# A change to a kernel

A Trainium2 kernel in Tile for eight cores. Each change is traced through the code before it is run; then its result is given, and at the end why.

## The inputs

From the reference program:

~~~python
kernel_name = 'mk_sandwich_d1_jaxref_r4_0dc602'
_drawn_inputs = setup_float32
def setup_float32(seed: int=0):
    np.random.seed(seed)
    _w = jnp.asarray
    def _L0_attn_setup():
        import jax, jax.numpy as jnp
        import numpy as np
        D_MODEL = 256
        NUM_HEADS = 16
        D_K = D_MODEL // NUM_HEADS
        B, S = (4, 512)
        key = jax.random.key(0)
        k1, k2, k3 = jax.random.split(key, 3)
        x = jax.random.normal(k1, (B, S, D_MODEL), dtype=jnp.float32)
        w_qkv = jax.random.normal(k2, (3, NUM_HEADS, D_K, D_MODEL), dtype=jnp.float32) / np.sqrt(D_MODEL)
        w_o = jax.random.normal(k3, (D_MODEL, D_MODEL), dtype=jnp.float32) / np.sqrt(D_MODEL)
        return {'x': x, 'w_qkv': w_qkv, 'w_o': w_o}
    _L0_attn_in = _L0_attn_setup()
    def _L0_ffn_setup():
        import jax, jax.numpy as jnp
        import numpy as np
        D_MODEL, D_FF, RANK = (256, 1024, 64)
        B, S = (4, 1024)
        key = jax.random.key(0)
        ks = jax.random.split(key, 7)
        return {'x': jax.random.normal(ks[0], (B, S, D_MODEL), dtype=jnp.float32), 'U1': jax.random.normal(ks[1], (D_MODEL, RANK), dtype=jnp.float32) * 0.02, 'V1': jax.random.normal(ks[2], (RANK, D_FF), dtype=jnp.float32) * 0.02, 'b1': jnp.zeros((D_FF,), dtype=jnp.float32), 'U2': jax.random.normal(ks[3], (D_FF, RANK), dtype=jnp.float32) * 0.02, 'V2': jax.random.normal(ks[4], (RANK, D_MODEL), dtype=jnp.float32) * 0.02, 'b2': jnp.zeros((D_MODEL,), dtype=jnp.float32)}
    _L0_ffn_in = _L0_ffn_setup()
    _d = {'L0_attn_x': _L0_attn_in['x'], 'L0_attn_w_qkv': _L0_attn_in['w_qkv'], 'L0_attn_w_o': _L0_attn_in['w_o'], 'L0_ffn_U1': _L0_ffn_in['U1'], 'L0_ffn_V1': _L0_ffn_in['V1'], 'L0_ffn_b1': _L0_ffn_in['b1'], 'L0_ffn_U2': _L0_ffn_in['U2'], 'L0_ffn_V2': _L0_ffn_in['V2'], 'L0_ffn_b2': _L0_ffn_in['b2']}
    _x0 = _d['L0_attn_x']
    _d['L0_attn_x'] = jax.random.normal(jax.random.fold_in(jax.random.key(0), 1), (8, 1024, 256), dtype=_x0.dtype)
    del _x0
    return _d
def setup_float32(seed=0):
    import zlib
    import numpy as np
    out = dict(_drawn_inputs(seed))
    spreads = {'L0_ffn_b1': (0.0, 0.1), 'L0_ffn_b2': (0.0, 0.1)}
    factors = {'L0_ffn_U1': 3.59, 'L0_ffn_V1': 3.605}
    for name, (base, spread) in spreads.items():
        noise = np.random.default_rng([zlib.crc32(name.encode()), seed]).standard_normal(out[name].shape)
        drawn = base * np.exp(spread * noise) if base else spread * noise
        out[name] = jnp.asarray(drawn.astype(out[name].dtype))
    for name, factor in factors.items():
        out[name] = (out[name] * factor).astype(out[name].dtype)
    return out
def setup_inputs():
    return {k: jnp.asarray(v).astype(jnp.bfloat16) for k, v in setup_float32(0).items()}
~~~

## The kernel

This version passes the check below.

~~~python
from contextlib import ExitStack
from concourse import mybir
from concourse.libnrt import ArmIdentity
from concourse.kernels.custom_comms.operand import get_peer_info
import concourse.bass as bass
from concourse.masks import make_identity
FP = mybir.dt.float32
BF = mybir.dt.bfloat16
AF = mybir.ActivationFunctionType
ALU = mybir.AluOpType
EPS = 1e-5
NCH = 4
CW = 256
def input_shard_spec():
    return {"L0_attn_x": (("core_a", "core_b", "hbm"), None, None)}
def kernel(tc, ins, outs):
    nc = tc.nc
    out = outs[0]
    x_d = ins["L0_attn_x"][0].rearrange("(c t p) m -> c p t m", c=NCH, p=128)
    wqkv_d = ins["L0_attn_w_qkv"].rearrange("q h k m -> (q h k) m").rearrange("(r p) m -> p r m", p=128)
    with tc.sbuf_pool(name="const", bufs=1) as cp, \
         tc.sbuf_pool(name="work", bufs=2) as wp, \
         tc.sbuf_pool(name="ptp", bufs=8) as ptp, \
         tc.psum_pool(name="scp", bufs=3) as scp, \
         tc.psum_pool(name="avp", bufs=1) as avp, \
         tc.psum_pool(name="msp", bufs=1) as msp:
        def ms(dt=FP):
            t = msp.tile([128, 512], FP, name="ms")
            return t[:] if dt == FP else t[:, 0:256].bitcast(dt)
        xs = [cp.tile([128, 2, 256], BF, name=f"x{c}") for c in range(NCH)]
        wq_sb = cp.tile([128, 6, 256], BF, name="wq_sb")
        wo_sb = cp.tile([128, 2, 256], BF, name="wo_sb")
        u1 = cp.tile([128, 2, 64], BF, name="u1")
        v1 = cp.tile([65, 1024], BF, name="v1")
        u2 = cp.tile([128, 8, 64], BF, name="u2")
        v2 = cp.tile([65, 256], BF, name="v2")
        nc.sync.dma_start(out=xs[0][:], in_=x_d[0])
        nc.scalar.dma_start(out=wq_sb[:], in_=wqkv_d)
        for c in range(1, NCH):
            nc.sync.dma_start(out=xs[c][:], in_=x_d[c])
        nc.sync.dma_start(out=wo_sb[:], in_=ins["L0_attn_w_o"].rearrange("(r p) d -> p r d", p=128))
        nc.sync.dma_start(out=u1[:], in_=ins["L0_ffn_U1"].rearrange("(c p) r -> p c r", p=128))
        nc.sync.dma_start(out=v1[0:64, :], in_=ins["L0_ffn_V1"][:, :])
        nc.sync.dma_start(out=v1[64:65, :], in_=ins["L0_ffn_b1"][:].unsqueeze(0))
        nc.sync.dma_start(out=u2[:], in_=ins["L0_ffn_U2"].rearrange("(c p) r -> p c r", p=128))
        nc.sync.dma_start(out=v2[0:64, :], in_=ins["L0_ffn_V2"][:, :])
        nc.sync.dma_start(out=v2[64:65, :], in_=ins["L0_ffn_b2"][:].unsqueeze(0))
        warm = cp.tile([128, 512], BF, name="warm")
        ident = cp.tile([128, 128], BF, name="ident")
        nhalf = cp.tile([128, 2], FP, name="nhalf")
        par = cp.tile([128, 2], FP, name="par")
        wT = cp.tile([128, 3, 2, 256], BF, name="wT")
        woT = cp.tile([128, 2, 256], BF, name="woT")
        va = cp.tile([128, 8, 16, 17], BF, name="va")
        xT = [cp.tile([128, 2, CW], BF, name=f"xT{c}") for c in range(NCH)]
        qs = [cp.tile([128, 2, CW], BF, name=f"qs{c}") for c in range(NCH)]
        qp2 = [cp.tile([128, 2, 8, CW], BF, name=f"qp{c}") for c in range(2)]
        qp = [qp2[c % 2] for c in range(NCH)]
        kT = [cp.tile([128, 2, CW], BF, name=f"kT{c}") for c in range(NCH)]
        x1 = [cp.tile([128, 2, 256], FP, name=f"x1_{c}") for c in range(NCH)]
        nmr = [cp.tile([128, 2], FP, name=f"nmr{c}") for c in range(5)]
        res = [cp.tile([128, 2, 256], BF, name=f"res{c}") for c in range(5)]
        pT1 = [cp.tile([65, CW], BF, name=f"pT1_{c}") for c in range(5)]
        qf = [cp.tile([65, CW], BF, name=f"qf_{c}") for c in range(5)]
        every = [cp.tile([128, 8, 512 if c < 3 else 256], BF, name=f"ev{c}") for c in range(5)]
        def stats(src, tag):
            k = len(src)
            st = wp.tile([128, 2, 6], FP, name="st" + tag)
            mv = wp.tile([128, 2, 2], FP, name="mv" + tag)
            ve = wp.tile([128, 2], FP, name="ve" + tag)
            rs = wp.tile([128, 2], FP, name="rs" + tag)
            for t in range(k):
                nc.vector.bn_stats(st[:, t, :], src[t])
            for t in range(k):
                nc.vector.bn_aggr(mv[:, t, :], st[:, t, :])
            nc.vector.tensor_scalar(ve[:, 0:k], mv[:, 0:k, 1], EPS, None, op0=ALU.add)
            nc.gpsimd.tensor_tensor(rs[:, 0:k], ve[:, 0:k], nhalf[:, 0:k], op=ALU.pow)
            return mv, rs
        def ln_T(src, dst, tag):
            k = len(src)
            mv, rs = stats(src, tag)
            yield 2
            xn = wp.tile([128, 2, 256], BF, name="xn" + tag)
            for t in range(k):
                nc.vector.tensor_scalar(xn[:, t, :], src[t], mv[:, t, 0:1], rs[:, t:t + 1],
                                        op0=ALU.subtract, op1=ALU.mult)
            yield 1
            to_T([xn[:, t, :] for t in range(k)], dst)
            yield 2
        def to_T(src, dst):
            k = len(src)
            ps = ms(BF)[:, 0:256 * k].rearrange("p (a q) -> p a q", a=2)
            for mc in range(2):
                for t in range(k):
                    nc.tensor.transpose(ps[:, mc, t * 128:(t + 1) * 128], src[t][:, mc * 128:(mc + 1) * 128], ident[:])
            nc.vector.tensor_copy(dst, ps)
        def wtrans(i):
            ps = scp.tile([128, 2, 1024], BF, name="sc")
            for r in range(2):
                for mc in range(2):
                    nc.tensor.transpose(ps[:, 0, mc * 256 + r * 128:mc * 256 + r * 128 + 128],
                                        wq_sb[:, 2 * i + r, mc * 128:(mc + 1) * 128], ident[:])
            dst = wT[:, i, :, :].rearrange("p c d -> p (c d)")
            (nc.vector.tensor_copy if i == 2 else nc.scalar.copy)(dst, ps[:, 0, 0:512])
        def pad_op(eng, c, s_, b, T):
            eng.tensor_scalar(qp[c][32 * s_:32 * s_ + 32, T, 2 * s_ + b, :], qs[c][32 * s_:32 * s_ + 32, T, :],
                              par[32 * s_:32 * s_ + 32, b:b + 1], None, op0=ALU.mult)
        def prep(c):
            yield from ln_T([xs[c][:, t, :] for t in range(2)], xT[c], "a")
            big = scp.tile([128, 2, 2, CW], FP, name="sc")
            for qk, dst in ((0, qs[c]), (1, kT[c])):
                for T in range(2):
                    for mc in range(2):
                        nc.tensor.matmul(big[:, qk, T, :], lhsT=wT[:, qk, mc, T * 128:(T + 1) * 128],
                                         rhs=xT[c][:, mc, :], start=(mc == 0), stop=(mc == 1))
                if c == 0 and qk == 1:
                    for T in range(2):
                        nc.scalar.copy(dst[:, T, :], big[:, qk, T, :])
                elif c == 0:
                    nc.vector.tensor_copy(dst[:, 0, :], big[:, qk, 0, :])
                    nc.scalar.copy(dst[:, 1, :], big[:, qk, 1, :])
                else:
                    nc.vector.tensor_copy(dst[:], big[:, qk, :, :])
                yield 1
                if qk == 0:
                    while c >= 2 and now[0] + 2 < last_S[2 * c - 3]:
                        yield 1
                    if c == 0:
                        for s_ in range(4):
                            for b in range(2):
                                pad_op(nc.vector, c, s_, b, 0)
                    elif c == 1:
                        for s_ in range(4):
                            for b in range(2):
                                pad_op(nc.vector, c, s_, b, slice(0, 2))
                    else:
                        for h in range(8):
                            nc.sync.dma_start(out=qp[c][16 * h:16 * h + 16, :, h, :], in_=qs[c][16 * h:16 * h + 16, :, :])
                    yield 1
            ps = ms().rearrange("p (t d) -> p t d", t=2)
            for t in range(2):
                for mc in range(2):
                    nc.tensor.matmul(ps[:, t, :], lhsT=xT[c][:, mc, t * 128:(t + 1) * 128], rhs=wT[:, 2, mc, :],
                                     start=(mc == 0), stop=(mc == 1))
            if c == 0:
                for s_ in range(4):
                    for b in range(2):
                        pad_op(nc.vector, c, s_, b, 1)
            nc.vector.tensor_copy(va[:, 2 * c:2 * c + 2, :, 0:16], ps.rearrange("p t (h d) -> p t h d", d=16))
            yield 2
        def wo_prep():
            ps = ms(BF).rearrange("p (a b) -> p a b", a=2)
            for r in range(2):
                for dc in range(2):
                    nc.tensor.transpose(ps[:, dc, r * 128:(r + 1) * 128], wo_sb[:, r, dc * 128:(dc + 1) * 128], ident[:])
            nc.vector.tensor_copy(woT[:], ps)
            yield 2
        units = [(0, 0, 0), (1, 0, 1), (1, 0, 0), (0, 1, 0), (1, 1, 1), (1, 1, 0)]
        for i in range(2, 8):
            units += [(i, 0, i), (i, 1, i)] + [(i, T, kb) for T in range(2) for kb in range(i)]
        N = len(units)
        a_order = [0, 3, 1, 2, 4, 5] + list(range(6, N))
        first_of, last_of, last_S = {}, {}, {}
        for n in a_order:
            first_of.setdefault(units[n][0], n)
            last_of[units[n][0]] = n
            last_S[units[n][0]] = max(n, last_S.get(units[n][0], 0))
        pieces = [(0, 1), (2, 3), (4, 5), (6,), (7,)]
        piece_of = {i: k for k, p in enumerate(pieces) for i in p}
        st_sc, st_pt, st_av, st_at = {}, {}, {}, {}
        def S(n):
            i, T, kb = units[n]
            sc = scp.tile([128, 8, 128], FP, name="sc")
            st_sc[n] = sc
            kk = kT[kb // 2][:, T, (kb % 2) * 128:(kb % 2) * 128 + 128]
            for b in range(2):
                nc.tensor.matmul(sc[:, 4 * b:4 * b + 4, :], lhsT=kk, rhs=qp[i // 2][:, T, 4 * b:4 * b + 4, (i % 2) * 128:(i % 2) * 128 + 128],
                                 start=True, stop=True)
        def E(n):
            i, T, kb = units[n]
            sc = st_sc.pop(n)
            pt = ptp.tile([128, 8, 128], BF, name="pt")
            st_pt[n] = pt
            nc.scalar.activation(pt[:], sc[:], AF.Exp, scale=0.25)
            if kb == i:
                nc.gpsimd.affine_select(out=pt[:], in_=pt[:], pattern=[[0, 8], [1, 128]],
                                        base=0, channel_multiplier=-1, compare_op=ALU.is_ge, fill=0.0)
        def A(n):
            i, T, kb = units[n]
            pt = st_pt.pop(n)
            first, last = n == first_of[i], n == last_of[i]
            if first:
                st_av[i] = avp.tile([128, 16, 17], FP, name="av")
            av = st_av[i]
            for hh in range(8):
                nc.tensor.matmul(av[:, T * 8 + hh, :], lhsT=pt[:, hh, :], rhs=va[:, kb, T * 8 + hh, :],
                                 start=(first and hh == 0), stop=last, skip_group_check=True)
            if last:
                p = piece_of[i]
                t = pieces[p].index(i)
                if t == 0:
                    st_at[p] = wp.tile([128, 2, 256], BF, name="at")
                rc = wp.tile([128, 16], FP, name="rc")
                nc.vector.reciprocal(rc[:], av[:, :, 16])
                nc.vector.tensor_tensor(st_at[p][:, t, :].rearrange("p (h d) -> p h d", d=16), av[:, :, 0:16],
                                        rc[:].unsqueeze(2).to_broadcast([128, 16, 16]), op=ALU.mult)
                if t == len(pieces[p]) - 1:
                    add(post(p), 2)
        def tok(tile_list, p):
            return [tile_list[i // 2][:, i % 2, :] for i in pieces[p]]
        def post(p):
            k = len(pieces[p])
            W = 128 * k
            at = st_at[p]
            nc.gpsimd.memset(pT1[p][64:65, 0:W], 1.0)
            nc.gpsimd.memset(qf[p][64:65, 0:W], 1.0)
            aT = wp.tile([128, 2, CW], BF, name="aT")
            to_T([at[:, t, :] for t in range(k)], aT[:, :, 0:W])
            yield 2
            ps = ms().rearrange("p (t m) -> p t m", t=2)
            for t in range(k):
                for dc in range(2):
                    nc.tensor.matmul(ps[:, t, :], lhsT=aT[:, dc, t * 128:(t + 1) * 128], rhs=woT[:, dc, :],
                                     start=(dc == 0), stop=(dc == 1))
            mv, rs = stats([ps[:, t, :] for t in range(k)], "b")
            yield ("hold", 2)
            xr, x1r = tok(xs, p), tok(x1, p)
            for t in range(k):
                nc.vector.scalar_tensor_tensor(x1r[t], ps[:, t, :], rs[:, t:t + 1], xr[t], op0=ALU.mult, op1=ALU.add)
            nc.vector.scalar_tensor_tensor(nmr[p][:, 0:k], mv[:, 0:k, 0], -1.0, rs[:, 0:k], op0=ALU.mult, op1=ALU.mult)
            yield 1
            hT = wp.tile([128, 2, CW], BF, name="hT")
            yield from ln_T(x1r, hT[:, :, 0:W], "c")
            pp = ms()[0:64, 0:W]
            for mc in range(2):
                nc.tensor.matmul(pp, lhsT=u1[:, mc, :], rhs=hT[:, mc, 0:W], start=(mc == 0), stop=(mc == 1))
            nc.vector.tensor_copy(pT1[p][0:64, 0:W], pp)
            yield 1
        gst = {}
        def ffn_h(p):
            k = len(pieces[p])
            W = 128 * k
            gst[p] = wp.tile([128, 8, CW], BF, name="gs")
            for hf in range(k):
                ph = scp.tile([128, 8 // k, W], FP, name="sc")
                for f in range(8 // k):
                    ff = hf * (8 // k) + f
                    nc.tensor.matmul(ph[:, f, :], lhsT=v1[:, ff * 128:(ff + 1) * 128], rhs=pT1[p][:, 0:W], start=True, stop=True)
                nc.scalar.activation(gst[p][:, hf * (8 // k):(hf + 1) * (8 // k), 0:W], ph[:], AF.Gelu_apprx_tanh)
        def ffn_o(p):
            k = len(pieces[p])
            W = 128 * k
            gs = gst[p]
            pq = ms()[0:64, 0:W]
            for f in range(8):
                nc.tensor.matmul(pq, lhsT=u2[:, f, :], rhs=gs[:, f, 0:W], start=(f == 0), stop=(f == 7))
            nc.vector.tensor_copy(qf[p][0:64, 0:W], pq)
            yield 2
            ps = ms().rearrange("p (t m) -> p t m", t=2)
            for t in range(k):
                nc.tensor.matmul(ps[:, t, :], lhsT=qf[p][:, t * 128:(t + 1) * 128], rhs=v2[:], start=True, stop=True)
            mv, rs = stats([ps[:, t, :] for t in range(k)], "d")
            yield ("hold", 2)
            cst = wp.tile([128, 2], FP, name="cst")
            nc.vector.tensor_tensor(cst[:, 0:k], mv[:, 0:k, 0], rs[:, 0:k], op=ALU.mult)
            nc.vector.tensor_tensor(cst[:, 0:k], nmr[p][:, 0:k], cst[:, 0:k], op=ALU.subtract)
            ft = wp.tile([128, 2, 256], FP, name="ft")
            x1r = tok(x1, p)
            for t in range(k):
                nc.vector.scalar_tensor_tensor(ft[:, t, :], ps[:, t, :], rs[:, t:t + 1], x1r[t], op0=ALU.mult, op1=ALU.add)
            for t in range(k):
                nc.vector.tensor_scalar(res[p][:, t, :], ft[:, t, :], cst[:, t:t + 1], None, op0=ALU.add)
            send(p)
            yield 1
        bg = []
        now = [0]
        held = []
        def add(gen, d=0, front=False):
            e = [now[0] + d, gen]
            bg.insert(0, e) if front else bg.append(e)
            return e
        def advance(e):
            try:
                r = next(e[1])
            except StopIteration:
                if e in bg:
                    bg.remove(e)
                return False
            if isinstance(r, tuple):
                held.append(e)
                r = r[1]
            e[0] = now[0] + r
            return True
        def step(force=False):
            if held:
                if force or held[0][0] <= now[0]:
                    advance(held.pop())
                return
            for e in list(bg):
                if force or e[0] <= now[0]:
                    if advance(e):
                        if e in bg:
                            bg.remove(e)
                            bg.append(e)
                        return
        def finish(e):
            while held:
                advance(held.pop())
            while advance(e):
                while held:
                    advance(held.pop())
        with ExitStack() as tail, tc.manual_schedule(engines={mybir.EngineType.PE, mybir.EngineType.Activation, mybir.EngineType.DVE, mybir.EngineType.Pool}):
            nc.vector.memset(warm[:], 0.0)
            make_identity(nc, ident[:])
            nc.gpsimd.memset(nhalf[:], -0.5)
            nc.vector.memset(qp[0][:, 0, :, :], 0.0)
            nc.gpsimd.memset(qp[0][:, 1, :, :], 0.0)
            wps = avp.tile([128, 512], FP, name="av")
            def heat(k):
                for _ in range(k):
                    nc.tensor.matmul(wps[:], lhsT=warm[:, 0:128], rhs=warm[:], start=True, stop=True)
            heat(10)
            nc.vector.tensor_reduce(par[:], ident[:].rearrange("p (s b d) -> p b s d", b=2, d=16), op=ALU.add, axis=mybir.AxisListType.XY)
            p0 = [0, prep(0)]
            advance(p0)
            for i in range(2):
                wtrans(i)
            heat(2)
            advance(p0)
            advance(p0)
            heat(3)
            advance(p0)
            advance(p0)
            advance(p0)
            pe = {1: add(prep(1))}
            S(0)
            nc.gpsimd.memset(qp[1][:, 0, :, :], 0.0)
            wtrans(2)
            advance(p0)
            S(1)
            nc.gpsimd.memset(va[:, :, :, 16:17], 1.0)
            nc.gpsimd.memset(qp[1][:, 1, :, :], 0.0)
            step()
            nxt = 0
            ready_av = 0
            for n in range(N):
                now[0] = n
                if n + 2 < N:
                    i2 = units[n + 2][0]
                    if n + 2 >= 6 and n + 2 == first_of[i2] and i2 % 2 == 0:
                        finish(pe[i2 // 2])
                    S(n + 2)
                E(n)
                for _ in range(2):
                    if nxt < N:
                        m = a_order[nxt]
                        i, T, kb = units[m]
                        if n < m + (3 if kb == i else 2) or (m == first_of[i] and n < ready_av):
                            break
                        A(m)
                        nxt += 1
                        if m == last_of[i]:
                            ready_av = n + 2
                if n == 2:
                    pe[2] = add(prep(2), 4)
                if n == 4:
                    add(wo_prep(), 2, True)
                if n == 14:
                    pe[3] = add(prep(3), 0)
                step()
                if n < 6:
                    step()
            while nxt < N:
                A(a_order[nxt])
                nxt += 1
            cc = tail.enter_context(tc.collective(replica_groups=[list(range(8))], shared_outs=[e[:] for e in every], sems=5))
            od = out.rearrange("r (i p) m -> i p r m", p=128)
            home = {ArmIdentity(k, n=128).logical: ArmIdentity(k, n=128).pa for k in range(128)}
            def send(p):
                W = 256 * len(pieces[p])
                mine = res[p][:].rearrange("p t m -> p (t m)")[:, 0:W]
                for arm in tc.SwitchCoreId([mybir.EngineType.Pool, mybir.EngineType.SP], n=128):
                    rank = arm.logical % 8
                    base = arm.logical - rank
                    if rank != 0:
                        to = get_peer_info(arm.pa, home[base])
                        cc.remote_dma(every[p][:, rank, :], mine, remote_sem=cc.sems[p], pid=to.peer_pid,
                                      routing_id=to.peer_routing_id, dma_engine_mask=to.peer_dma_mask)
                    else:
                        if p == 0:
                            cc.wait_entry_barrier(synchronizes=[])
                        inc = sum(bin(get_peer_info(home[base + r], arm.pa).peer_dma_mask).count("1") for r in range(1, 8))
                        cc.wait_inc(cc.sems[p], inc, acquire=[every[p][:]])
                        for t, i in enumerate(pieces[p]):
                            nc.sync.dma_start(out=od[i][:, 1:8, :], in_=every[p][:, 1:8, t * 256:(t + 1) * 256])
                            nc.sync.dma_start(out=od[i][:, 0, :], in_=res[p][:, t, :])
            for p in range(4):
                step(True)
                step(True)
                ffn_h(p)
                add(ffn_o(p))
            while bg:
                step(True)
            ffn_h(4)
            finish(add(ffn_o(4)))
~~~

## The check

Each version is built for the chip and then run in the instruction-level simulator with its race detector on. The run must end, and the outputs must be finite and agree with the reference within bounds. A version can fail by a data race, a semaphore race, a deadlock, NaN or inf, wrong values, a read of memory that it has not written, or a refusal by the build. The simulator fills memory that was never written with NaN and refuses most reads of bytes that still belong to an earlier tile. Tile gives a tile its slot at its first write; tiles of one tag take their slots in the order in which the code first writes them, while other ready work may be reordered; a deadlock over slots is found when the kernel is built.

## Change 1, to the kernel above

~~~diff
--- before.py
+++ after.py
@@ -20,13 +20,17 @@
     wqkv_d = ins["L0_attn_w_qkv"].rearrange("q h k m -> (q h k) m").rearrange("(r p) m -> p r m", p=128)
     with tc.sbuf_pool(name="const", bufs=1) as cp, \
          tc.sbuf_pool(name="work", bufs=2) as wp, \
-         tc.sbuf_pool(name="ptp", bufs=8) as ptp, \
-         tc.psum_pool(name="scp", bufs=3) as scp, \
-         tc.psum_pool(name="avp", bufs=1) as avp, \
-         tc.psum_pool(name="msp", bufs=1) as msp:
+         tc.sbuf_pool(name="ptp", bufs=8) as ptp, tc.sbuf_pool(name="gsp", bufs=3) as gp_, \
+         tc.psum_pool(name="psp", bufs=1) as psp:
+        def bank(b, n=1, dt=FP):
+            t = psp.tile([128, 512 * n], FP, name=f"bank{b}_{n}", offset=2048 * b)
+            return t[:] if dt == FP else t[:].bitcast(dt)
+        pair_n = [0]
+        def pair():
+            pair_n[0] += 1
+            return 2 * ((pair_n[0] - 1) % 3)
         def ms(dt=FP):
-            t = msp.tile([128, 512], FP, name="ms")
-            return t[:] if dt == FP else t[:, 0:256].bitcast(dt)
+            return bank(7, 1, dt)
         xs = [cp.tile([128, 2, 256], BF, name=f"x{c}") for c in range(NCH)]
         wq_sb = cp.tile([128, 6, 256], BF, name="wq_sb")
         wo_sb = cp.tile([128, 2, 256], BF, name="wo_sb")
@@ -34,6 +38,7 @@
         v1 = cp.tile([65, 1024], BF, name="v1")
         u2 = cp.tile([128, 8, 64], BF, name="u2")
         v2 = cp.tile([65, 256], BF, name="v2")
+        v2c = cp.tile([65, 1, 256], BF, name="v2c")
         nc.sync.dma_start(out=xs[0][:], in_=x_d[0])
         nc.scalar.dma_start(out=wq_sb[:], in_=wqkv_d)
         for c in range(1, NCH):
@@ -58,23 +63,20 @@
         qp = [qp2[c % 2] for c in range(NCH)]
         kT = [cp.tile([128, 2, CW], BF, name=f"kT{c}") for c in range(NCH)]
         x1 = [cp.tile([128, 2, 256], FP, name=f"x1_{c}") for c in range(NCH)]
-        nmr = [cp.tile([128, 2], FP, name=f"nmr{c}") for c in range(5)]
-        res = [cp.tile([128, 2, 256], BF, name=f"res{c}") for c in range(5)]
+        res = [cp.tile([128, 256], BF, name=f"res{i}") for i in range(8)]
         pT1 = [cp.tile([65, CW], BF, name=f"pT1_{c}") for c in range(5)]
-        qf = [cp.tile([65, CW], BF, name=f"qf_{c}") for c in range(5)]
-        every = [cp.tile([128, 8, 512 if c < 3 else 256], BF, name=f"ev{c}") for c in range(5)]
+        qf = [cp.tile([65, 128], BF, name=f"qf{i}") for i in range(8)]
+        every = [cp.tile([128, 8, 256], BF, name=f"ev{i}") for i in range(8)]
         def stats(src, tag):
             k = len(src)
             st = wp.tile([128, 2, 6], FP, name="st" + tag)
             mv = wp.tile([128, 2, 2], FP, name="mv" + tag)
-            ve = wp.tile([128, 2], FP, name="ve" + tag)
             rs = wp.tile([128, 2], FP, name="rs" + tag)
             for t in range(k):
                 nc.vector.bn_stats(st[:, t, :], src[t])
             for t in range(k):
                 nc.vector.bn_aggr(mv[:, t, :], st[:, t, :])
-            nc.vector.tensor_scalar(ve[:, 0:k], mv[:, 0:k, 1], EPS, None, op0=ALU.add)
-            nc.gpsimd.tensor_tensor(rs[:, 0:k], ve[:, 0:k], nhalf[:, 0:k], op=ALU.pow)
+            nc.gpsimd.tensor_scalar(rs[:, 0:k], mv[:, 0:k, 1], EPS, -0.5, op0=ALU.add, op1=ALU.pow)
             return mv, rs
         def ln_T(src, dst, tag):
             k = len(src)
@@ -95,32 +97,33 @@
                     nc.tensor.transpose(ps[:, mc, t * 128:(t + 1) * 128], src[t][:, mc * 128:(mc + 1) * 128], ident[:])
             nc.vector.tensor_copy(dst, ps)
         def wtrans(i):
-            ps = scp.tile([128, 2, 1024], BF, name="sc")
+            ps = bank(pair(), 1, BF)
             for r in range(2):
                 for mc in range(2):
-                    nc.tensor.transpose(ps[:, 0, mc * 256 + r * 128:mc * 256 + r * 128 + 128],
+                    nc.tensor.transpose(ps[:, mc * 256 + r * 128:mc * 256 + r * 128 + 128],
                                         wq_sb[:, 2 * i + r, mc * 128:(mc + 1) * 128], ident[:])
             dst = wT[:, i, :, :].rearrange("p c d -> p (c d)")
-            (nc.vector.tensor_copy if i == 2 else nc.scalar.copy)(dst, ps[:, 0, 0:512])
+            (nc.vector.tensor_copy if i == 2 else nc.scalar.copy)(dst, ps[:, 0:512])
         def pad_op(eng, c, s_, b, T):
             eng.tensor_scalar(qp[c][32 * s_:32 * s_ + 32, T, 2 * s_ + b, :], qs[c][32 * s_:32 * s_ + 32, T, :],
                               par[32 * s_:32 * s_ + 32, b:b + 1], None, op0=ALU.mult)
         def prep(c):
             yield from ln_T([xs[c][:, t, :] for t in range(2)], xT[c], "a")
-            big = scp.tile([128, 2, 2, CW], FP, name="sc")
+            pb = pair()
             for qk, dst in ((0, qs[c]), (1, kT[c])):
+                big = bank(pb + qk).rearrange("p (t q) -> p t q", t=2)
                 for T in range(2):
                     for mc in range(2):
-                        nc.tensor.matmul(big[:, qk, T, :], lhsT=wT[:, qk, mc, T * 128:(T + 1) * 128],
+                        nc.tensor.matmul(big[:, T, :], lhsT=wT[:, qk, mc, T * 128:(T + 1) * 128],
                                          rhs=xT[c][:, mc, :], start=(mc == 0), stop=(mc == 1))
                 if c == 0 and qk == 1:
                     for T in range(2):
-                        nc.scalar.copy(dst[:, T, :], big[:, qk, T, :])
+                        nc.scalar.copy(dst[:, T, :], big[:, T, :])
                 elif c == 0:
-                    nc.vector.tensor_copy(dst[:, 0, :], big[:, qk, 0, :])
-                    nc.scalar.copy(dst[:, 1, :], big[:, qk, 1, :])
+                    nc.vector.tensor_copy(dst[:, 0, :], big[:, 0, :])
+                    nc.scalar.copy(dst[:, 1, :], big[:, 1, :])
                 else:
-                    nc.vector.tensor_copy(dst[:], big[:, qk, :, :])
+                    nc.vector.tensor_copy(dst[:], big)
                 yield 1
                 if qk == 0:
                     while c >= 2 and now[0] + 2 < last_S[2 * c - 3]:
@@ -149,12 +152,24 @@
             nc.vector.tensor_copy(va[:, 2 * c:2 * c + 2, :, 0:16], ps.rearrange("p t (h d) -> p t h d", d=16))
             yield 2
         def wo_prep():
-            ps = ms(BF).rearrange("p (a b) -> p a b", a=2)
+            ps = ms(BF)[:, 0:512].rearrange("p (a b) -> p a b", a=2)
             for r in range(2):
                 for dc in range(2):
                     nc.tensor.transpose(ps[:, dc, r * 128:(r + 1) * 128], wo_sb[:, r, dc * 128:(dc + 1) * 128], ident[:])
-            nc.vector.tensor_copy(woT[:], ps)
+            centre(woT, ps, 128, 2)
             yield 2
+        def centre(dst, src, p, k):
+            st = wp.tile([128, 2, 6], FP, name="stw")
+            mv = wp.tile([128, 2, 2], FP, name="mvw")
+            for j in range(k):
+                nc.vector.bn_stats(st[0:p, j, :], src[:, j, :])
+            for j in range(k):
+                nc.vector.bn_aggr(mv[0:p, j, :], st[0:p, j, :])
+            for j in range(k):
+                nc.vector.tensor_scalar(dst[:, j, :], src[:, j, :], mv[0:p, j, 0:1], None, op0=ALU.subtract)
+        def v2_prep():
+            centre(v2c, v2[:].unsqueeze(1), 65, 1)
+            yield 1
         units = [(0, 0, 0), (1, 0, 1), (1, 0, 0), (0, 1, 0), (1, 1, 1), (1, 1, 0)]
         for i in range(2, 8):
             units += [(i, 0, i), (i, 1, i)] + [(i, T, kb) for T in range(2) for kb in range(i)]
@@ -170,7 +185,7 @@
         st_sc, st_pt, st_av, st_at = {}, {}, {}, {}
         def S(n):
             i, T, kb = units[n]
-            sc = scp.tile([128, 8, 128], FP, name="sc")
+            sc = bank(pair(), 2).rearrange("p (h q) -> p h q", h=8)
             st_sc[n] = sc
             kk = kT[kb // 2][:, T, (kb % 2) * 128:(kb % 2) * 128 + 128]
             for b in range(2):
@@ -181,7 +196,7 @@
             sc = st_sc.pop(n)
             pt = ptp.tile([128, 8, 128], BF, name="pt")
             st_pt[n] = pt
-            nc.scalar.activation(pt[:], sc[:], AF.Exp, scale=0.25)
+            nc.scalar.activation(pt[:], sc, AF.Exp, scale=0.25)
             if kb == i:
                 nc.gpsimd.affine_select(out=pt[:], in_=pt[:], pattern=[[0, 8], [1, 128]],
                                         base=0, channel_multiplier=-1, compare_op=ALU.is_ge, fill=0.0)
@@ -190,7 +205,7 @@
             pt = st_pt.pop(n)
             first, last = n == first_of[i], n == last_of[i]
             if first:
-                st_av[i] = avp.tile([128, 16, 17], FP, name="av")
+                st_av[i] = bank(6)[:, 0:272].rearrange("p (h d) -> p h d", d=17)
             av = st_av[i]
             for hh in range(8):
                 nc.tensor.matmul(av[:, T * 8 + hh, :], lhsT=pt[:, hh, :], rhs=va[:, kb, T * 8 + hh, :],
@@ -205,7 +220,7 @@
                 nc.vector.tensor_tensor(st_at[p][:, t, :].rearrange("p (h d) -> p h d", d=16), av[:, :, 0:16],
                                         rc[:].unsqueeze(2).to_broadcast([128, 16, 16]), op=ALU.mult)
                 if t == len(pieces[p]) - 1:
-                    add(post(p), 2)
+                    add(post(p), 0 if p == 4 else 2)
         def tok(tile_list, p):
             return [tile_list[i // 2][:, i % 2, :] for i in pieces[p]]
         def post(p):
@@ -213,7 +228,8 @@
             W = 128 * k
             at = st_at[p]
             nc.gpsimd.memset(pT1[p][64:65, 0:W], 1.0)
-            nc.gpsimd.memset(qf[p][64:65, 0:W], 1.0)
+            for i in pieces[p]:
+                nc.gpsimd.memset(qf[i][64:65, :], 1.0)
             aT = wp.tile([128, 2, CW], BF, name="aT")
             to_T([at[:, t, :] for t in range(k)], aT[:, :, 0:W])
             yield 2
@@ -227,7 +243,6 @@
             xr, x1r = tok(xs, p), tok(x1, p)
             for t in range(k):
                 nc.vector.scalar_tensor_tensor(x1r[t], ps[:, t, :], rs[:, t:t + 1], xr[t], op0=ALU.mult, op1=ALU.add)
-            nc.vector.scalar_tensor_tensor(nmr[p][:, 0:k], mv[:, 0:k, 0], -1.0, rs[:, 0:k], op0=ALU.mult, op1=ALU.mult)
             yield 1
             hT = wp.tile([128, 2, CW], BF, name="hT")
             yield from ln_T(x1r, hT[:, :, 0:W], "c")
@@ -236,42 +251,32 @@
                 nc.tensor.matmul(pp, lhsT=u1[:, mc, :], rhs=hT[:, mc, 0:W], start=(mc == 0), stop=(mc == 1))
             nc.vector.tensor_copy(pT1[p][0:64, 0:W], pp)
             yield 1
-        gst = {}
-        def ffn_h(p):
-            k = len(pieces[p])
-            W = 128 * k
-            gst[p] = wp.tile([128, 8, CW], BF, name="gs")
-            for hf in range(k):
-                ph = scp.tile([128, 8 // k, W], FP, name="sc")
-                for f in range(8 // k):
-                    ff = hf * (8 // k) + f
-                    nc.tensor.matmul(ph[:, f, :], lhsT=v1[:, ff * 128:(ff + 1) * 128], rhs=pT1[p][:, 0:W], start=True, stop=True)
-                nc.scalar.activation(gst[p][:, hf * (8 // k):(hf + 1) * (8 // k), 0:W], ph[:], AF.Gelu_apprx_tanh)
-        def ffn_o(p):
-            k = len(pieces[p])
-            W = 128 * k
-            gs = gst[p]
-            pq = ms()[0:64, 0:W]
+        gst, fst = {}, {}
+        def H(i):
+            ph = bank(pairH(i), 2)
+            p = piece_of[i]
+            o = 128 * pieces[p].index(i)
             for f in range(8):
-                nc.tensor.matmul(pq, lhsT=u2[:, f, :], rhs=gs[:, f, 0:W], start=(f == 0), stop=(f == 7))
-            nc.vector.tensor_copy(qf[p][0:64, 0:W], pq)
-            yield 2
-            ps = ms().rearrange("p (t m) -> p t m", t=2)
-            for t in range(k):
-                nc.tensor.matmul(ps[:, t, :], lhsT=qf[p][:, t * 128:(t + 1) * 128], rhs=v2[:], start=True, stop=True)
-            mv, rs = stats([ps[:, t, :] for t in range(k)], "d")
-            yield ("hold", 2)
-            cst = wp.tile([128, 2], FP, name="cst")
-            nc.vector.tensor_tensor(cst[:, 0:k], mv[:, 0:k, 0], rs[:, 0:k], op=ALU.mult)
-            nc.vector.tensor_tensor(cst[:, 0:k], nmr[p][:, 0:k], cst[:, 0:k], op=ALU.subtract)
-            ft = wp.tile([128, 2, 256], FP, name="ft")
-            x1r = tok(x1, p)
-            for t in range(k):
-                nc.vector.scalar_tensor_tensor(ft[:, t, :], ps[:, t, :], rs[:, t:t + 1], x1r[t], op0=ALU.mult, op1=ALU.add)
-            for t in range(k):
-                nc.vector.tensor_scalar(res[p][:, t, :], ft[:, t, :], cst[:, t:t + 1], None, op0=ALU.add)
-            send(p)
-            yield 1
+                nc.tensor.matmul(ph[:, f * 128:(f + 1) * 128], lhsT=v1[:, f * 128:(f + 1) * 128], rhs=pT1[p][:, o:o + 128], start=True, stop=True)
+            fst[i] = ph
+        def G(i):
+            gst[i] = gp_.tile([128, 8, 128], BF, name="gs")
+            nc.scalar.activation(gst[i][:], fst[i].rearrange("p (f q) -> p f q", f=8), AF.Gelu_apprx_tanh)
+        def Q(i):
+            pq = bank(6)[0:64, 0:128]
+            for f in range(8):
+                nc.tensor.matmul(pq, lhsT=u2[:, f, :], rhs=gst[i][:, f, :], start=(f == 0), stop=(f == 7))
+            nc.vector.tensor_copy(qf[i][0:64, :], pq)
+        def F(i):
+            ps = bank(4 + i % 2)[:, 0:256]
+            nc.tensor.matmul(ps, lhsT=qf[i][:], rhs=v2c[:, 0, :], start=True, stop=True)
+            fst[i] = ps, stats([ps], f"d{i % 2}")[1]
+        def O(i):
+            ps, rs = fst[i]
+            nc.vector.scalar_tensor_tensor(res[i][:], ps, rs[:, 0:1], x1[i // 2][:, i % 2, :], op0=ALU.mult, op1=ALU.add)
+            send(i)
+        def pairH(i):
+            return 2 * (i % 2)
         bg = []
         now = [0]
         held = []
@@ -315,10 +320,10 @@
             nc.gpsimd.memset(nhalf[:], -0.5)
             nc.vector.memset(qp[0][:, 0, :, :], 0.0)
             nc.gpsimd.memset(qp[0][:, 1, :, :], 0.0)
-            wps = avp.tile([128, 512], FP, name="av")
+            wps = bank(6)
             def heat(k):
                 for _ in range(k):
-                    nc.tensor.matmul(wps[:], lhsT=warm[:, 0:128], rhs=warm[:], start=True, stop=True)
+                    nc.tensor.matmul(wps, lhsT=warm[:, 0:128], rhs=warm[:], start=True, stop=True)
             heat(10)
             nc.vector.tensor_reduce(par[:], ident[:].rearrange("p (s b d) -> p b s d", b=2, d=16), op=ALU.add, axis=mybir.AxisListType.XY)
             p0 = [0, prep(0)]
@@ -365,41 +370,56 @@
                     pe[2] = add(prep(2), 4)
                 if n == 4:
                     add(wo_prep(), 2, True)
+                if n == 24:
+                    add(v2_prep(), 0)
                 if n == 14:
                     pe[3] = add(prep(3), 0)
                 step()
                 if n < 6:
                     step()
-            while nxt < N:
-                A(a_order[nxt])
-                nxt += 1
-            cc = tail.enter_context(tc.collective(replica_groups=[list(range(8))], shared_outs=[e[:] for e in every], sems=5))
+            cc = tail.enter_context(tc.collective(replica_groups=[list(range(8))], shared_outs=[e[:] for e in every], sems=8))
             od = out.rearrange("r (i p) m -> i p r m", p=128)
             home = {ArmIdentity(k, n=128).logical: ArmIdentity(k, n=128).pa for k in range(128)}
-            def send(p):
-                W = 256 * len(pieces[p])
-                mine = res[p][:].rearrange("p t m -> p (t m)")[:, 0:W]
+            def send(i):
                 for arm in tc.SwitchCoreId([mybir.EngineType.Pool, mybir.EngineType.SP], n=128):
                     rank = arm.logical % 8
                     base = arm.logical - rank
                     if rank != 0:
                         to = get_peer_info(arm.pa, home[base])
-                        cc.remote_dma(every[p][:, rank, :], mine, remote_sem=cc.sems[p], pid=to.peer_pid,
+                        cc.remote_dma(every[i][:, rank, :], res[i][:], remote_sem=cc.sems[i], pid=to.peer_pid,
                                       routing_id=to.peer_routing_id, dma_engine_mask=to.peer_dma_mask)
                     else:
-                        if p == 0:
+                        if i == 0:
                             cc.wait_entry_barrier(synchronizes=[])
                         inc = sum(bin(get_peer_info(home[base + r], arm.pa).peer_dma_mask).count("1") for r in range(1, 8))
-                        cc.wait_inc(cc.sems[p], inc, acquire=[every[p][:]])
-                        for t, i in enumerate(pieces[p]):
-                            nc.sync.dma_start(out=od[i][:, 1:8, :], in_=every[p][:, 1:8, t * 256:(t + 1) * 256])
-                            nc.sync.dma_start(out=od[i][:, 0, :], in_=res[p][:, t, :])
-            for p in range(4):
-                step(True)
-                step(True)
-                ffn_h(p)
-                add(ffn_o(p))
+                        cc.wait_inc(cc.sems[i], inc, acquire=[every[i][:]])
+                        nc.sync.dma_start(out=od[i][:, 1:8, :], in_=every[i][:, 1:8, :])
+                        nc.sync.dma_start(out=od[i][:, 0, :], in_=res[i][:])
             while bg:
                 step(True)
-            ffn_h(4)
-            finish(add(ffn_o(4)))
+            H(0)
+            while nxt < N - 1:
+                A(a_order[nxt])
+                nxt += 1
+            H(1)
+            A(a_order[nxt])
+            chain = bg.pop()[1]
+            next(chain)
+            for i in range(7):
+                G(i)
+                if i in (0, 2, 4, 5, 6):
+                    next(chain)
+                Q(i)
+                if i < 5:
+                    H(i + 2)
+                if i >= 1:
+                    O(i - 1)
+                F(i)
+            for _ in chain:
+                pass
+            H(7)
+            G(7)
+            O(6)
+            Q(7)
+            F(7)
+            O(7)
~~~

### Trace

1. The diff in order.
   - Pools: `scp`, `avp`, `msp` become `psp` with fixed offsets. `pair()` rotates bank pairs 0-1, 2-3, 4-5; bank 6 takes `av` and heat, bank 7 takes `ms`. `gsp` has three slots.
   - `v2c` is added and `nmr` dropped; `res`, `qf`, `every` become eight tiles each.
   - `stats`: add and pow fuse into one Pool `tensor_scalar`; `ve` goes.
   - `wtrans`, `prep`, `S` and `A` take banks; `prep` now has two one-bank tiles.
   - `centre` works on `woT` and `v2c`; `v2_prep` is queued at n=24.
   - `ffn_h`/`ffn_o` become H, G, Q, F, O; `post(4)` gets delay 0.
   - Collective: eight semaphores, `send(i)` per block, and a new tail.

2. PSUM size and shapes. Eight banks of 2 KiB: pairs reach bank 5, then 6 and 7. `bank(b, 2)` is 1024 fp32, starting on an even bank, so S's halves of 512 and H's slices of 128 never cross a bank. `ms(BF)` is now 1024 wide: `to_T` cuts `0:256 * k`, and `wo_prep` cuts `[:, 0:512]`. `av` takes 272 columns. All rearranges divide.

3. Does the pair rotation wait for something later on its own queue? Order: wtrans(0) pair 0, wtrans(1) pair 2, prep(0) pair 4, S(0) pair 0, wtrans(2) pair 2, S(1) pair 4, S(2) pair 0. S(2) needs E(0), an ACT instruction whose only inputs are from S(0), earlier on PE. S(1) needs the copies of prep(0)'s banks 4 and 5, whose matmuls come earlier.

4. `prep` no longer holds the whole pair across its yields. For c=2, `pb` is taken, bank pb is written and copied, then units may pass at the two `yield 1` before the K half while S reuses `bank(pb, 2)`. The K half then writes `bank(pb + qk)` in the middle of the rotation. Could it overwrite live scores? It is a fresh tile over those bytes, so its first write needs the older S tile released, after that unit's E. That E may be later in the code, but on ACT, and its input comes from S already on PE; ACT has no prep copy for c≥2. The next S there waits for DVE's copy, itself fed by an earlier PE matmul. No cycle forms.

5. Bank 6. `wps` is last written by heat(3), before any A. Each `av` starts with `start=(first and hh == 0)`; the Trainium skill (PSUM) says that this clears the bits of the whole bank, so later heads overwrite first and then add. In the tail, is `av` of block 7 still open when something else takes bank 6? The loop `while bg` uses bank 7 only, H(0) and H(1) use 0-3, and Q(0) comes after the last A and its DVE reads. No other group enters.

6. Bank 7 under the split chain. `post(4)` writes `ps` and runs stats at i=0, then reads `ps` at i=2. Between these, G, Q, H, O, F touch 0-6 only. The earlier posts keep the `("hold", 2)` mechanism. Closed.

7. Does `bg.pop()` find the right generator? N = 6 + 66 = 72 with 12 + 54 = 66; block 7 owns 56 to 71, and `last_of[7]` is 71. At n=71 a unit needs n ≥ m + 2, so A(70) and A(71) remain at least, and post(3), added after A(55), is drained by `while bg` at the latest. `while nxt < N - 1` leaves A(71), which adds post(4) to an empty `bg`. Correct.

8. Chain count. `post` yields after transpose, hold, x1, three times in `ln_T`, then after `pp`. `next(chain)` once does the transpose; i=0 does wo and stats, i=2 x1, i=4 stats, i=5 xn, i=6 the transpose. `for _ in chain` does `pp` and the copy into `pT1[4]`, before H(7). `x1[3][:, 1, :]` is therefore written before O(7), and `x1[3][:, 0, :]` by post(3) before O(6).

9. Tail banks by hand. H(0) 0-1, H(1) 2-3; at i=0 G(0) reads 0-1, then H(2) writes 0-1. At i=4 H(6) follows G(4) on 0-1. H(7) takes 2-3 after G(5). F(0) bank 4, F(1) bank 5; O(0) at i=1 reads bank 4, F(2) rewrites it at i=2. `fst[i]` holds `ph` until G(i), then F(i) replaces it with a tuple for O(i). For i=7: H, G, O(6), Q, F, O. `gs` has three slots and one consumer, Q(i), right after.

10. Algebra without `nmr` and `cst`. Previously the final value was x + rs·ps − mean·rs, for both sublayers. `centre(woT, ps, 128, 2)` subtracts each row's mean over m, so each token's mean of `ps` is near zero. `v2c` does the same on 65 rows, bias row included. Variances do not change, and LN of `x1` ignores a per-token shift. Rounding of centred weights to bf16 is the size of the other bf16 roundings. `res` is then x1 + rs·ps. Values agree.

11. First writers. `v2c` is written by `v2_prep`, queued at n=24 and at the latest drained by `while bg`, before F(0). `woT` is written as before. `qf[i][64:65]` is set in `post` for every i in its piece, and `0:64` by Q(i). `centre` slices `0:p`, so `st` and `mv` are read only where written. `gst[i]` is full.

12. Legality of the Pool `tensor_scalar`: `mv`, immediates and `rs` are in SBUF. The Trainium skill (GPSIMD) bars only PSUM there; `ps` goes through DVE's bn_stats. O reads one PSUM tensor, `ps`, with `x1` and `rs` in SBUF. The passing kernel already ran ALU.pow on Pool, so the operation is known there.

13. Collective. `every` totals 8 × 4 KiB, as before. Each block has its own `cc.sems[i]` and one remote DMA per peer, with `inc` summing seven peers; no increment of another block meets that wait. The entry wait occurs at i == 0, the first send. Rank 0's wait holds back no other rank, since peers read nothing from it.

14. Weighing: the riskiest access is the K half of `prep` writing bank pb+1 among score tiles; the release after the covering E orders it, and PE has already issued what E needs. The remaining doubt is how the builder treats fixed-offset tiles of different tags. No fault was found on the page, so a pass is expected.

Verdict before the run: it passes the check (chance of passing: 77 in 100).

### Result

The version was refused by the build.

~~~text
AssertionError: tensor_scalar on nc.gpsimd: op0=add and op1=pow must each be one of bypass, add, subtract, mult, max, min, is_equal, is_gt, is_ge, is_le, is_lt, the Pool engine's TENSOR_SCALAR op set (neuron-cc: NCC_IXCG966 "Instruction engine check failed (Pool)"; a bit-vector op pair is a Vector-engine-only form there, NCC_IBIR766). not_equal and the bit-vector ops run on nc.vector.tensor_scalar; divide, pow, mod and abs_max on neither engine's tensor_scalar
~~~

## Trying a fix

The build refuses `nc.gpsimd.tensor_scalar` with `op0=add and op1=pow`: pow is absent from the Pool set that the message lists. The line is in `stats`, `op0=ALU.add, op1=ALU.pow`, where the change fused two instructions and dropped `ve`. Step 12 took pow as known on Pool, but the passing kernel ran it there through `tensor_tensor`, a different instruction, with the add in a DVE `tensor_scalar`. The message also bars pow from `nc.vector.tensor_scalar`, so moving the fused line to DVE would not help. A repair must form the variance plus `EPS` and raise it to -0.5 with admitted forms. All callers, tags "a", "b", "c", "d0" and "d1", share `stats`, so one place mends all. `nhalf` is still allocated and filled with -0.5; the other printed `tensor_scalar` calls use DVE without pow.

~~~diff
--- before.py
+++ after.py
@@ -72,4 +72,5 @@
             st = wp.tile([128, 2, 6], FP, name="st" + tag)
             mv = wp.tile([128, 2, 2], FP, name="mv" + tag)
+            ve = wp.tile([128, 2], FP, name="ve" + tag)
             rs = wp.tile([128, 2], FP, name="rs" + tag)
             for t in range(k):
@@ -77,5 +78,6 @@
             for t in range(k):
                 nc.vector.bn_aggr(mv[:, t, :], st[:, t, :])
-            nc.gpsimd.tensor_scalar(rs[:, 0:k], mv[:, 0:k, 1], EPS, -0.5, op0=ALU.add, op1=ALU.pow)
+            nc.vector.tensor_scalar(ve[:, 0:k], mv[:, 0:k, 1], EPS, None, op0=ALU.add)
+            nc.gpsimd.tensor_tensor(rs[:, 0:k], ve[:, 0:k], nhalf[:, 0:k], op=ALU.pow)
             return mv, rs
         def ln_T(src, dst, tag):
~~~

Both restored instructions passed in the kernel above, with the same shapes, and `nhalf` is written before the first `stats`. Five small `ve` tags of two slots add little SBUF, and DVE's add needs only its own earlier `bn_aggr`, so no new cycle appears. The refusal came early, so it may hide a fault in the fixed-offset banks, the K half of `prep`, the tail or the eight semaphores. A count over these shows none, so a pass is more likely than not. Chance of passing: 74 in 100.

The patched version passed the check.

The run confirms the repair of `stats`, and with it the new banks, chain and eight sends pass the check; the patched version was not run on a chip. The patch cures the fault for the check and gives up only the fused add and pow, with `ve` back. The forecast says "DVE's add needs only its own earlier `bn_aggr`": once a `ve` slot is reused, the add also waits for Pool's earlier read of it.

## Why change 1 failed

Each instruction form has its own operation set on each engine, and both operations of a `tensor_scalar` have to be in it. The rule comes from the build's message. Before the change the add ran on the Vector engine, and Pool took the power through `nc.gpsimd.tensor_tensor` with the exponents in `nhalf`. The assertion fires when the instruction is created, first from `advance(p0)` through `prep(0)` and `ln_T`, before any send is built.

On a chip. The build refuses this version, so no program exists and nothing reaches a chip.

The trace in hindsight. Step 12 went wrong. It says "The passing kernel already ran ALU.pow on Pool, so the operation is known there." Legality was carried from `tensor_tensor` to `tensor_scalar` without a check; only the memory of the operands was tested. The printed code gave a warning: the old kernel held a tile `nhalf` filled with -0.5 only to supply an exponent as a tensor, and split the add onto the Vector engine, although a fused scalar form would have been shorter.

Step 14 inherited the error: it placed the remaining doubt in the fixed-offset tiles and said that no fault was found on the page. Step 13's count holds: `every` was three tiles of 8 × 512 and two of 8 × 256 in BF, 32 KiB per partition, and is now eight of 4 KiB. The patched version passed with the banks, chain and sends that steps 3 to 9 and 13 traced.

To carry over. When a change fuses two instructions into one `tensor_scalar`, or puts a `tensor_scalar` on another engine, check each of `op0` and `op1` against the set that this instruction takes on that engine; `pow` passing in `nc.gpsimd.tensor_tensor` says nothing of `nc.gpsimd.tensor_scalar`.
